# A change to a kernel

A Trainium2 kernel in raw Bass. Each change is traced through the code before it is run; then its result is given, and at the end why.

## The inputs

From the reference program:

~~~python
kernel_name = 'mk_hybrid_d2_jaxref_r8_187ce4'
~~~

The reference program's inputs, by name, type and shape:

~~~text
L0_attn_a_X: float32 [4, 512, 128]
L0_attn_a_Wq: float32 [128, 1024]
L0_attn_a_Wk: float32 [128, 256]
L0_attn_a_Wv: float32 [128, 256]
L0_attn_a_Wpost: float32 [1024, 128]
L0_attn_b_Wq: float32 [128, 256]
L0_attn_b_Wk: float32 [128, 256]
L0_attn_b_Wv: float32 [128, 128]
L0_attn_b_Wo: float32 [128, 128]
L0_attn_b_lambda_q1: float32 [8]
L0_attn_b_lambda_k1: float32 [8]
L0_attn_b_lambda_q2: float32 [8]
L0_attn_b_lambda_k2: float32 [8]
L0_attn_b_gamma: float32 [128]
L0_attn_b_beta: float32 [128]
L0_ffn_W_r: float32 [128, 128]
L0_ffn_W_k: float32 [128, 128]
L0_ffn_W_v: float32 [128, 128]
L0_ffn_mu_r: float32 [128]
L0_ffn_mu_k: float32 [128]
L1_attn_a_cpe1_w: float32 [128, 1, 3]
L1_attn_a_cpe1_b: float32 [128]
L1_attn_a_norm1_g: float32 [128]
L1_attn_a_norm1_b: float32 [128]
L1_attn_a_in_w: float32 [128, 128]
L1_attn_a_in_b: float32 [128]
L1_attn_a_actp_w: float32 [128, 128]
L1_attn_a_actp_b: float32 [128]
L1_attn_a_dwc_w: float32 [128, 1, 3]
L1_attn_a_dwc_b: float32 [128]
L1_attn_a_qk_w: float32 [128, 256]
L1_attn_a_qk_b: float32 [256]
L1_attn_a_lepe_w: float32 [128, 1, 3]
L1_attn_a_lepe_b: float32 [128]
L1_attn_a_out_w: float32 [128, 128]
L1_attn_a_out_b: float32 [128]
L1_attn_a_cpe2_w: float32 [128, 1, 3]
L1_attn_a_cpe2_b: float32 [128]
L1_attn_a_norm2_g: float32 [128]
L1_attn_a_norm2_b: float32 [128]
L1_attn_a_fc1_w: float32 [128, 512]
L1_attn_a_fc1_b: float32 [512]
L1_attn_a_fc2_w: float32 [512, 128]
L1_attn_a_fc2_b: float32 [128]
L1_attn_b_wq_w: float32 [128, 128]
L1_attn_b_wq_b: float32 [128]
L1_attn_b_wk_w: float32 [128, 128]
L1_attn_b_wk_b: float32 [128]
L1_attn_b_wv_w: float32 [128, 128]
L1_attn_b_wv_b: float32 [128]
L1_attn_b_wo_w: float32 [128, 128]
L1_attn_b_wo_b: float32 [128]
L1_ffn_w_router: float32 [128, 8]
L1_ffn_w_gating: float32 [128, 8]
L1_ffn_w_gate: float32 [8, 128, 512]
L1_ffn_w_up: float32 [8, 128, 512]
L1_ffn_w_down: float32 [8, 512, 128]
~~~

## The kernel

This version passes the check below. Parts that the changes do not touch are left out, as marked.

~~~python
from contextlib import ExitStack
import numpy as np
import concourse.bass as bass
from concourse import mybir
P = 128
C = 128
B = 4
T = 512
N = B * T
NT = N // P
TPC = T // P
HH = 4
D8 = 8
DA = 64
NE = 8
FF = 512
FB = FF // P
UNITS = HH * TPC
SPLIT8 = 3
ROWS8 = SPLIT8 * SPLIT8 * D8
SHIFT8 = 96
NSH = 2 * HH
EPS = 1e-5
F32 = mybir.dt.float32
BF16 = mybir.dt.bfloat16
ALU = mybir.AluOpType
ACT = mybir.ActivationFunctionType
AX = mybir.AxisListType
W_COLS = [
# ... lines 30 to 36 left out
K_COLS = [("ident", 128), ("mean", 128), ("rope", 128), ("ropeT", 128), ("block", 128), ("pick", 6)]
V_COLS = [
# ... lines 39 to 44 left out
LAMBDA_INIT = 0.8 - 0.6 * float(np.exp(-0.3 * 11))
def offsets(cols):
    at, out = 0, {}
    for name, n in cols:
        out[name] = (at, n)
        at += n
    return out, at
def run_groups(eng, ng, body, head=2, tail=2):
    loops = (ng - head - tail) // 3
    for g in range(head):
        body(g, g % 3, g // 3)
    with eng.Fori(0, loops) as t:
        for q in range(head, head + 3):
            body(3 * t + q, q % 3, t + q // 3)
    for g in range(3 * loops + head, ng):
        body(g, g % 3, g // 3)
def build(nc, x_in, wts, cst, vec, moe_w, stack_const, ident_bf, out):
    wofs, wn = offsets(W_COLS)
    kofs, kn = offsets(K_COLS)
    with ExitStack() as ctx:
        def sb(name, shape, dt=F32):
            return ctx.enter_context(nc.sbuf_tensor(name, shape, dt))
        sems = {}
        def sem(name):
            if name not in sems:
                sems[name] = ctx.enter_context(nc.semaphore(name))
            return sems[name]
        def dram(name, shape, dt):
            return nc.dram_tensor(name, shape, dt, kind="Internal").ap()
# ... lines 74 to 84 left out
        pbuf = sb("pbuf", [P, 8, T])
# ... lines 86 to 91 left out
        identb = sb("identb", [P, P], BF16)
        wog = xn[:, 0:6 * P].rearrange("p (m n) -> p m n", m=3)
        osum = sq[:, 0:2 * T].rearrange("p (s t) -> p s t", s=2)
        onorm = std[:, 0:2 * T].rearrange("p (s t) -> p s t", s=2)
        maskrow = sq[:, N // 2:N].bitcast(BF16)
        mx = sb("mx", [P, UNITS])
        shift = sb("shift", [P, TPC, 2, HH], BF16)
# ... lines 99 to 101 left out
        rsum = sb("rsum", [P, UNITS])
        ps = ctx.enter_context(nc.psum_tensor("ps", [P, 8, T], F32))
        def w(name, a=0, n=None):
            o, full = wofs[name]
            return wsb[:, o + a:o + a + (full - a if n is None else n)]
        def k(name):
            o, n = kofs[name]
            return ksb[:, o:o + n]
        def v(name):
            i = V_COLS.index(name)
            return vsb[:, i:i + 1]
        def ch(t, c):
            return t[:, c * T:(c + 1) * T]
        def bf_view(at, n):
            return arena[:, at:at + n // 2].bitcast(BF16)
        st_a = [bf_view(1024 * i, 2048).rearrange("p (h t) -> p h t", h=HH) for i in range(3)]
        st_b = [bf_view(3072 + 1024 * i, 2048).rearrange("p (h t) -> p h t", h=HH) for i in range(3)]
        st_c = [bf_view(6144 + 1024 * i, 2048).rearrange("p (h t) -> p h t", h=HH) for i in range(3)]
        ka = [bf_view(9216 + 256 * i, 512) for i in range(3)]
        va = [arena[:, 9984 + 768 * i:9984 + 768 * (i + 1)].rearrange("p (k n) -> p k n", k=TPC) for i in range(3)]
        vn = [arena[:, 9984 + 512 * i:9984 + 512 * (i + 1)].rearrange("p (k h n) -> p k h n", k=TPC, h=HH)
              for i in range(3)]
# ... lines 124 to 132 left out
        score = [ps[:, i, :] for i in range(2)]
        tscore = [ps[:, 2 + i, :] for i in range(2)]
        o_bank = [ps[:, 4 + i, :] for i in range(2)]
        sh_bank, pr_bank = ps[:, 6, :], ps[:, 7, :]
        block = ctx.enter_context(nc.Block())
        dchain = [0]
        def link(dve, ins):
            dchain[0] += 1
            ins.then_inc(sem("dve_chain"), 1)
            dve.wait_ge(sem("dve_chain"), dchain[0])
        def stage_end(eng, s):
            eng.drain().then_inc(sem("stage_done"), 1)
            eng.wait_ge(sem("stage_done"), 5 * s)
        def ln_pe(pe, i, src, src_ready=None):
# ... lines 147 to 156 left out
            for c in range(B):
# ... lines 158 to 162 left out
                last.then_inc(sem("ln_bc"), 1)
        def ln_act(act, i, dst):
            for c in range(B):
                act.wait_ge(sem("ln_cent"), B * i + c + 1)
                nc.scalar.activation(ch(sq, c), ch(dst, c), ACT.Square).then_inc(sem("ln_sq"), 1)
            for c in range(B):
                act.wait_ge(sem("ln_var"), B * i + c + 1)
                nc.scalar.activation(dev[:, TPC * c:TPC * (c + 1)], bankB[c][:, 0:TPC], ACT.Sqrt, bias=v("eps")) \
                    .then_inc(sem("ln_std"), 1)
        def ln_dve(dve, i, src, dst, g=None, b=None):
            for c in range(B):
                dve.wait_ge(sem("ln_mean"), B * i + c + 1)
                nc.vector.tensor_tensor(ch(dst, c), ch(src, c), bankA[c], ALU.subtract).then_inc(sem("ln_cent"), 1)
            for c in range(B):
                dve.wait_ge(sem("ln_std"), B * i + c + 1)
                nc.vector.reciprocal(rdev[:, TPC * c:TPC * (c + 1)], dev[:, TPC * c:TPC * (c + 1)]) \
                    .then_inc(sem("ln_rec"), 1)
            for c in range(B):
# ... lines 181 to 185 left out
                last.then_inc(sem("ln_out"), 1)
        def conv_dve(dve, dst, src, c, center, left, right, bias):
            d, s = ch(dst, c), ch(src, c)
            link(dve, nc.vector.tensor_scalar(d, s, v(center), v(bias), ALU.mult, ALU.add))
# ... lines 190 to 212 left out
        NQA, NKA = 8, 2
        NPA = NQA + NKA
# ... lines 215 to 282 left out
        NGA = 16
        def aload(sp, g, m):
# ... lines 285 to 288 left out
            sp.dma_start(st_c[m][0:DA], a_k[bass.ds(g, 1), 0].rearrange("g d t -> d g t")
                         .broadcast_to([DA, HH, T])).then_inc(s, 16)
            sp.dma_start(va[m][:, :, DA:2 * DA], a_v[bass.ds(g, 1)].rearrange("g p k d -> (g p) k d")).then_inc(s, 16)
        def a_sp(sp):
            for m in range(3):
# ... lines 294 to 297 left out
            def body(g, m, o):
                if isinstance(g, int) and g + 2 >= NGA:
                    return
                if not (isinstance(g, int) and g == 0):
                    sp.wait_ge(sem("a_av"), UNITS * g)
                aload(sp, g + 2, (m + 2) % 3)
            run_groups(sp, NGA, body)
            sp.wait_ge(sem("a_sel"), 48)
        def a_pe(pe):
            def pass1(m, u, slot):
                h, i = u // TPC, u % TPC
                q = slice(i * P, (i + 1) * P)
                nc.tensor.matmul(score[slot], st_a[m][:, h, q], ka[m], start=True, stop=False)
                nc.tensor.matmul(score[slot], st_b[m][0:DA, h, q], st_c[m][0:DA, h, :], start=False,
                                 stop=True).then_inc(sem("a_s"), 1)
            def values(g, m, u, first):
                h, i = u // TPC, u % TPC
                pe.wait_ge(sem("a_exp"), UNITS * g + u + 1)
                if i == 0 and not (first and h < 2):
                    pe.wait_ge(sem("a_oset"), HH * g + h - 1)
                o = DA if h % 2 == 0 else 0
                nc.tensor.matmul(o_bank[h % 2], va[m][:, i, o:o + P], pbuf[:, u % 4, :], start=(i == 0),
                                 stop=(i == TPC - 1)).then_inc(sem("a_av"), 1)
            def turn_sums(g, pair):
                pe.wait_ge(sem("a_oset"), HH * g + 2 * pair + 2)
                for i in range(TPC):
                    for j in range(2):
                        last = nc.tensor.matmul(sh_bank[:, 2 * i + j:2 * i + j + 1], osum[:, j, i * P:(i + 1) * P],
                                                k("pick")[:, HH + j:HH + j + 1], start=True, stop=True)
                last.then_inc(sem("a_sums"), 1)
            def spread(g, pair):
                pe.wait_ge(sem("a_rec"), 2 * g + pair + 1)
                for i in range(TPC):
                    for j in range(2):
                        last = nc.tensor.matmul(sh_bank[DA * j:DA * j + DA, i * P:(i + 1) * P],
                                                rsum[:, 2 * i + j:2 * i + j + 1].broadcast_to([P, DA]), k("ident"),
                                                start=True, stop=True)
                last.then_inc(sem("a_spread"), 1)
            def project(g, m, pair, first):
                if pair == 0:
                    pe.wait_ge(sem("a_wset"), g + 1)
                    if not first:
                        pe.wait_ge(sem("a_add"), g)
                pe.wait_ge(sem("a_norm"), HH * g + 2 * pair + 2)
                nc.tensor.matmul(pr_bank, wog[:, m, pair * P:(pair + 1) * P], onorm[:, pair, :],
                                 start=(pair == 0), stop=(pair == 1)).then_inc(sem("a_pr"), 1)
            def turn_shift(g):
                pe.wait_ge(sem("a_shift"), g + 1)
                for i in range(TPC):
                    last = nc.tensor.matmul(sh_bank[0:NSH, i * P:(i + 1) * P], shift[:, i, :, :], identb[:, :],
                                            start=True, stop=True)
                last.then_inc(sem("a_turn"), 1)
            pe.wait_ge(sem("a_got0"), 80)
            for u in range(UNITS):
                if u >= 2:
                    pe.wait_ge(sem("a_max"), u - 1)
                pass1(0, u, u % 2)
            turn_shift(0)
            def body(g, m, o):
                first = isinstance(g, int) and g == 0
                last = isinstance(g, int) and g == NGA - 1
                m1 = (m + 1) % 3
                if first:
                    pe.wait_ge(sem("a_sel"), 48)
                    pe.wait_ge(sem("a_ones"), 1)
                if not last:
                    pe.wait_ge(sem(f"a_got{m1}"), 80 * (o + (m + 1) // 3 + 1))
                for u in range(UNITS):
                    h, i = u // TPC, u % TPC
                    if not last:
                        pe.wait_ge(sem("a_max"), UNITS * (g + 1) + u - 1)
                        pass1(m1, u, u % 2)
                    if i == 0:
                        pe.wait_ge(sem("a_shset"), HH * g + h + 1)
                    if not (first and u < 2):
                        pe.wait_ge(sem("a_exp"), UNITS * g + u - 1)
                    q = slice(i * P, (i + 1) * P)
                    nc.tensor.matmul(tscore[u % 2], ka[m][:, q], st_a[m][:, h, :], start=True, stop=False)
                    nc.tensor.matmul(tscore[u % 2], st_c[m][0:DA + NSH, h, q], st_b[m][0:DA + NSH, h, :],
                                     start=False, stop=True).then_inc(sem("a_t"), 1)
                    if u >= 1:
                        values(g, m, u - 1, first)
                    if not first and u == 1:
                        pe.wait_ge(sem("a_shset"), HH * g + HH)
                        turn_sums(g - 1, 1)
                    if not first and u == 3:
                        spread(g - 1, 1)
                    if not first and u == 5:
                        project(g - 1, (m + 2) % 3, 1, first)
                    if u == 10:
                        if first:
                            pe.wait_ge(sem("a_shset"), HH)
                        turn_sums(g, 0)
                    if u == 12:
                        spread(g, 0)
                    if u == 14:
                        project(g, m, 0, first)
                if not last:
                    turn_shift(g + 1)
                values(g, m, UNITS - 1, first)
            run_groups(pe, NGA, body)
            turn_sums(NGA - 1, 1)
            spread(NGA - 1, 1)
            project(NGA - 1, (NGA - 1) % 3, 1, False)
        def a_act(act):
            def shifts(g, m):
                act.wait_ge(sem("a_turn"), g + 1)
                for h in range(HH):
                    nc.scalar.activation(st_b[m][DA:DA + NSH, h, :], sh_bank[0:NSH, :], ACT.Copy) \
                        .then_inc(sem("a_shset"), 1)
            shifts(0, 0)
            def body(g, m, o):
                first = isinstance(g, int) and g == 0
                last = isinstance(g, int) and g == NGA - 1
                def copy_out(h):
                    act.wait_ge(sem("a_av"), UNITS * g + TPC * h + TPC)
                    if not (first and h < 2):
                        act.wait_ge(sem("a_norm"), HH * g + h - 1)
                    nc.scalar.activation(osum[:, h % 2, :], o_bank[h % 2], ACT.Copy).then_inc(sem("a_oset"), 1)
                for u in range(UNITS):
                    act.wait_ge(sem("a_t"), UNITS * g + u + 1)
                    if not (first and u < 4):
                        act.wait_ge(sem("a_av"), UNITS * g + u - 3)
                    nc.scalar.activation(pbuf[:, u % 4, :], tscore[u % 2], ACT.Exp, scale=DA ** -0.5) \
                        .then_inc(sem("a_exp"), 1)
                    if u % TPC == 1 and u > TPC:
                        copy_out(u // TPC - 1)
                if not last:
                    shifts(g + 1, (m + 1) % 3)
                copy_out(HH - 1)
            run_groups(act, NGA, body)
        def a_dve(dve):
            def row_max(n, u):
                dve.wait_ge(sem("a_s"), n)
                h, i = u // TPC, u % TPC
                nc.vector.reduce_max(mx[:, i * HH + h:i * HH + h + 1], score[u % 2], AX.X).then_inc(sem("a_max"), 1)
            def negate(n, g):
                dve.wait_ge(sem("a_max"), n)
                m3 = mx[:, :].rearrange("p (i h) -> p i h", i=TPC)
                nc.vector.tensor_scalar(shift[:, :, 0, :], m3, -1.0, None, ALU.mult).then_inc(sem("a_shift_hi"), 1)
                dve.wait_ge(sem("a_shift_hi"), g + 1)
                nc.vector.scalar_tensor_tensor(shift[:, :, 1, :], m3, -1.0, shift[:, :, 0, :], ALU.mult,
                                               ALU.subtract).then_inc(sem("a_shift"), 1)
            def add(g):
                dve.wait_ge(sem("a_pr"), 2 * g + 2)
                at = (g // HH) * T
                nc.vector.tensor_tensor(x[:, bass.ds(at, T)], x[:, bass.ds(at, T)], pr_bank, ALU.add) \
                    .then_inc(sem("a_add"), 1)
            def recip(g, pair):
                dve.wait_ge(sem("a_sums"), 2 * g + pair + 1)
                nc.vector.reciprocal(rsum[:, 0:2 * TPC], sh_bank[:, 0:2 * TPC]).then_inc(sem("a_rec"), 1)
            def norm(g, pair, first):
                dve.wait_ge(sem("a_spread"), 2 * g + pair + 1)
                if not first:
                    dve.wait_ge(sem("a_pr"), 2 * g + pair - 1)
                for j in range(2):
                    r = slice(DA * j, DA * j + DA)
                    nc.vector.tensor_tensor(onorm[r, pair, :], osum[r, j, :], sh_bank[r, :], ALU.mult) \
                        .then_inc(sem("a_norm"), 1)
            for u in range(UNITS):
                row_max(u + 1, u)
            negate(UNITS, 0)
            def body(g, m, o):
                first = isinstance(g, int) and g == 0
                last = isinstance(g, int) and g == NGA - 1
                for u in range(UNITS):
                    if not last:
                        row_max(UNITS * (g + 1) + u + 1, u)
                    if not first and u == 2:
                        recip(g - 1, 1)
                    if not first and u == 3:
                        norm(g - 1, 1, isinstance(g, int) and g == 1)
                    if not first and u == 5:
                        add(g - 1)
                    if u == 11:
                        recip(g, 0)
                    if u == 12:
                        norm(g, 0, first)
                if not last:
                    negate(UNITS * (g + 2), g + 1)
            run_groups(dve, NGA, body)
            recip(NGA - 1, 1)
            norm(NGA - 1, 1, False)
            add(NGA - 1)
# ... lines 482 to 486 left out
            def body(g, m, o):
                if not (isinstance(g, int) and g < 3):
                    pool.wait_ge(sem("a_pr"), 2 * g - 4)
                kv = g % HH
                nc.gpsimd.tensor_copy(wog[:, m, :], wsb[:, bass.ds(kv * (2 * P) + wofs["a_wpost"][0], 2 * P)]) \
                    .then_inc(sem("a_wset"), 1)
            run_groups(pool, NGA, body, 3, 0)
        class Narrow:
# ... lines 495 to 501 left out
            def s(self, name):
                return sem(f"n_{name}")
            def base(self, name):
                if self.before is None:
                    return 0
                e = self.before
                if name[:3] == "got":
                    return 96 * len(range(int(name[3]), e.ng, 3))
                if name[:3] == "put":
                    return 32 * (e.np // 4)
                once = {"mask": 1, "maskput": 16, "rows": 96, "ones": 1, "vproj": NT, "vset": NT}
                if name in once:
                    return once[name]
                if name in ("proj", "full", "rest", "mid", "hi", "lo"):
                    return e.np
                return e.ng * {"s": UNITS, "max": UNITS, "t": UNITS, "exp": UNITS, "shset": HH, "av": TPC}.get(name, 1)
# ... lines 518 to 647 left out
                def body(g, m, o):
                    if isinstance(g, int) and g + 2 >= self.ng:
                        return
                    if not (isinstance(g, int) and g == 0):
                        sp.wait_ge(self.s("t"), self.base("t") + UNITS * g)
                    self.load(sp, g + 2, (m + 2) % 3)
                run_groups(sp, self.ng, body)
            def main_pe(self, pe):
                def pass1(m, u):
                    i, h = u // HH, u % HH
                    nc.tensor.matmul(score[u % 2], st_a[m][0:ROWS8 + 2, h, i * P:(i + 1) * P],
                                     st_c[m][0:ROWS8 + 2, h, :], start=True, stop=True).then_inc(self.s("s"), 1)
                def values(g, m, i, first):
                    pe.wait_ge(self.s("exp"), self.base("exp") + UNITS * g + HH * (i + 1))
                    if i == 0:
                        pe.wait_ge(self.s("vst"), self.base("vst") + g + 1)
                        if not first:
                            pe.wait_ge(self.s("oset"), self.base("oset") + g)
                    for h in range(HH):
                        last = nc.tensor.matmul(o_bank[0][32 * h:32 * h + 32, :], vn[m][:, i, h, :],
                                                pbuf[:, HH * (i % 2) + h, :], start=(i == 0), stop=(i == TPC - 1))
                    last.then_inc(self.s("av"), 1)
                def turn_sums(g):
                    pe.wait_ge(self.s("oset"), self.base("oset") + g + 1)
                    for i in range(TPC):
                        last = nc.tensor.matmul(o_bank[1][:, HH * i:HH * i + HH], osum[:, 0, i * P:(i + 1) * P],
                                                k("pick")[:, 0:HH], start=True, stop=True)
                    last.then_inc(self.s("sums"), 1)
                def spread(g):
                    pe.wait_ge(self.s("rec"), self.base("rec") + g + 1)
                    for i in range(TPC):
                        for j in range(HH):
                            last = nc.tensor.matmul(o_bank[1][32 * j:32 * j + 32, i * P:(i + 1) * P],
                                                    rsum[:, HH * i + j:HH * i + j + 1].broadcast_to([P, 32]),
                                                    k("ident"), start=True, stop=True)
                    last.then_inc(self.s("spread"), 1)
                def project(g, m, first):
                    pe.wait_ge(self.s("norm"), self.base("norm") + g + 1)
                    if not first:
                        pe.wait_ge(self.s("add"), self.base("add") + g)
                    nc.tensor.matmul(pr_bank, wog[:, m, 0:P], onorm[:, 0, :], start=True, stop=True) \
                        .then_inc(self.s("pr"), 1)
                def turn_shift(g):
                    pe.wait_ge(self.s("shift"), self.base("shift") + g + 1)
                    for i in range(TPC):
                        last = nc.tensor.matmul(sh_bank[0:NSH, i * P:(i + 1) * P], shift[:, i, :, :], identb[:, :],
                                                start=True, stop=True)
                    last.then_inc(self.s("turn"), 1)
                pe.wait_ge(self.s("got0"), self.base("got0") + 96)
                for u in range(UNITS):
                    if u >= 2:
                        pe.wait_ge(self.s("max"), self.base("max") + u - 1)
                    pass1(0, u)
                turn_shift(0)
                def body(g, m, o):
                    first = isinstance(g, int) and g == 0
                    last = isinstance(g, int) and g == self.ng - 1
                    m1 = (m + 1) % 3
                    if not last:
                        pe.wait_ge(self.s(f"got{m1}"), self.base(f"got{m1}") + 96 * (o + (m + 1) // 3 + 1))
                    for u in range(UNITS):
                        i, h = u // HH, u % HH
                        if not last:
                            pe.wait_ge(self.s("max"), self.base("max") + UNITS * (g + 1) + u - 1)
                            pass1(m1, u)
                        if i == 0:
                            pe.wait_ge(self.s("shset"), self.base("shset") + HH * g + h + 1)
                        if not (first and u < 2):
                            pe.wait_ge(self.s("exp"), self.base("exp") + UNITS * g + u - 1)
                        nc.tensor.matmul(tscore[u % 2], st_c[m][0:SHIFT8 + NSH, h, i * P:(i + 1) * P],
                                         st_a[m][0:SHIFT8 + NSH, h, :], start=True, stop=True).then_inc(self.s("t"), 1)
                        if u == 2 and not first:
                            turn_sums(g - 1)
                        if u == 6 and not first:
                            spread(g - 1)
                        if u == 11 and not first:
                            project(g - 1, (m + 2) % 3, isinstance(g, int) and g == 1)
                        if h == 1 and i >= 1:
                            values(g, m, i - 1, first)
                    if not last:
                        turn_shift(g + 1)
                    values(g, m, TPC - 1, first)
                run_groups(pe, self.ng, body)
                turn_sums(self.ng - 1)
                spread(self.ng - 1)
                project(self.ng - 1, (self.ng - 1) % 3, False)
            def main_act(self, act):
                def shifts(g, m):
                    act.wait_ge(self.s("turn"), self.base("turn") + g + 1)
                    for h in range(HH):
                        nc.scalar.activation(st_a[m][SHIFT8:SHIFT8 + NSH, h, :], sh_bank[0:NSH, :], ACT.Copy) \
                            .then_inc(self.s("shset"), 1)
                shifts(0, 0)
                def body(g, m, o):
                    first = isinstance(g, int) and g == 0
                    last = isinstance(g, int) and g == self.ng - 1
                    for u in range(UNITS):
                        act.wait_ge(self.s("t"), self.base("t") + UNITS * g + u + 1)
                        if u % HH == 0 and not (first and u < 2 * HH):
                            act.wait_ge(self.s("av"), self.base("av") + TPC * g + u // HH - 1)
                        nc.scalar.activation(pbuf[:, u % 8, :], tscore[u % 2], ACT.Exp, scale=D8 ** -0.5) \
                            .then_inc(self.s("exp"), 1)
                    if not last:
                        shifts(g + 1, (m + 1) % 3)
                    act.wait_ge(self.s("av"), self.base("av") + TPC * g + TPC)
                    if not first:
                        act.wait_ge(self.s("norm"), self.base("norm") + g)
                    nc.scalar.activation(osum[:, 0, :], o_bank[0], ACT.Copy).then_inc(self.s("oset"), 1)
                run_groups(act, self.ng, body)
            def main_dve(self, dve):
                def row_max(n, u):
                    dve.wait_ge(self.s("s"), self.base("s") + n)
                    nc.vector.reduce_max(mx[:, u:u + 1], score[u % 2], AX.X).then_inc(self.s("max"), 1)
                def negate(n, g):
                    dve.wait_ge(self.s("max"), self.base("max") + n)
                    m3 = mx[:, :].rearrange("p (i h) -> p i h", i=TPC)
                    nc.vector.tensor_scalar(shift[:, :, 0, :], m3, -1.0, None, ALU.mult).then_inc(self.s("shift_hi"), 1)
                    dve.wait_ge(self.s("shift_hi"), self.base("shift_hi") + g + 1)
                    nc.vector.scalar_tensor_tensor(shift[:, :, 1, :], m3, -1.0, shift[:, :, 0, :], ALU.mult,
                                                   ALU.subtract).then_inc(self.s("shift"), 1)
                def recip(g):
                    dve.wait_ge(self.s("sums"), self.base("sums") + g + 1)
                    nc.vector.reciprocal(rsum[:, :], o_bank[1][:, 0:UNITS]).then_inc(self.s("rec"), 1)
                def norm(g, first):
                    dve.wait_ge(self.s("spread"), self.base("spread") + g + 1)
                    if not first:
                        dve.wait_ge(self.s("pr"), self.base("pr") + g)
                    nc.vector.tensor_tensor(onorm[:, 0, :], osum[:, 0, :], o_bank[1], ALU.mult) \
                        .then_inc(self.s("norm"), 1)
                def add(g):
                    dve.wait_ge(self.s("pr"), self.base("pr") + g + 1)
                    at = (g // self.gpb) * T
                    dst = x if self.masked else acc_narrow
                    nc.vector.tensor_tensor(dst[:, bass.ds(at, T)], dst[:, bass.ds(at, T)], pr_bank, ALU.add) \
                        .then_inc(self.s("add"), 1)
                for u in range(UNITS):
                    row_max(u + 1, u)
                negate(UNITS, 0)
                def body(g, m, o):
                    first = isinstance(g, int) and g == 0
                    last = isinstance(g, int) and g == self.ng - 1
                    for u in range(UNITS):
                        if not last:
                            row_max(UNITS * (g + 1) + u + 1, u)
                        if u == 4 and not first:
                            recip(g - 1)
                        if u == 8 and not first:
                            norm(g - 1, isinstance(g, int) and g == 1)
                        if u == 13 and not first:
                            add(g - 1)
                    if not last:
                        negate(UNITS * (g + 2), g + 1)
                run_groups(dve, self.ng, body)
                recip(self.ng - 1)
                norm(self.ng - 1, False)
                add(self.ng - 1)
            def main_pool(self, pool):
                def body(g, m, o):
                    b = g // self.gpb
                    gb = g % self.gpb
                    if not (isinstance(g, int) and g < 3):
                        pool.wait_ge(self.s("pr"), self.base("pr") + g - 2)
                    vt = ub[0]
                    if self.masked:
                        src = vt[:, bass.ds(b * T + gb * (HH * D8), (TPC - 1) * C + HH * D8)]
                        for i in range(TPC):
                            nc.gpsimd.tensor_copy(vn[m][:, i, :, 0:D8],
                                                  src[:, i * C:i * C + HH * D8].rearrange("p (h d) -> p h d", h=HH))
                    else:
                        src = vt[:, bass.ds(b * T + gb * (2 * D8), (TPC - 1) * C + 2 * D8)]
                        for i in range(TPC):
                            for s2 in range(2):
                                nc.gpsimd.tensor_copy(
                                    vn[m][:, i, :, 0:D8].rearrange("p (h s) d -> p h s d", s=2)[:, :, s2, :],
                                    src[:, i * C:i * C + 2 * D8].rearrange("p (h d) -> p h d", h=2))
                    nc.gpsimd.tensor_copy(wog[:, m, 0:P], wsb[:, bass.ds(gb * P + wofs[f"{self.n}_wo"][0], P)]) \
                        .then_inc(self.s("vst"), 1)
# ... lines 825 to 868 left out
        EQ, EK = ub
        KF = pb[0]
        TOK = pb[1]
        KT = [parts_out[:, 2 * j:2 * j + 2, :, :].rearrange("p a b t -> p (a b t)").bitcast(F32)[:, 0:T]
# ... lines 873 to 876 left out
        def sub(t, c):
            return t[:, c * P:(c + 1) * P]
# ... lines 879 to 1033 left out
        NU = NE * FB
# ... lines 1035 to 1110 left out
                def scaled(e):
                    dve.wait_ge(sem("e_w"), cc * NE + e + 1)
                    nc.vector.tensor_tensor(xs[e % 2], xn[:, at], w_bank, ALU.mult).then_inc(sem("e_xs"), 1)
# ... lines 1114 to 1295 left out
def kernel(**inputs):
# ... lines 1297 to 1301 left out
    def narrow(wt, tensors):
        return wt.reshape(C, tensors, 4, HH, D8).transpose(0, 1, 2, 4, 3).reshape(C, -1)
    def narrow_vec(b):
        return b.reshape(4, HH, D8).transpose(0, 2, 1).reshape(-1)
# ... lines 1306 to 1352 left out
    aps = [nc.dram_tensor(n, t.shape, mybir.dt.from_np(t.dtype), kind="ExternalInput").ap() for n, t in arrays.items()]
    out = nc.dram_tensor("out", (B, T, C), F32, kind="ExternalOutput").ap()
    build(nc, *aps, out)
    got = run_bass_kernel_spmd(nc, [arrays], core_ids=[0])
    return got.results[0]["out"]
~~~

## The check

Each version is built for the chip and then run in the instruction-level simulator with its race detector on. The run must end, and the outputs must be finite and agree with the reference within bounds. A version can fail by a data race, a semaphore race, a deadlock, NaN or inf, wrong values, a read of memory that it has not written, or a refusal by the build. The simulator fills memory that was never written with NaN and refuses most reads of bytes that still belong to an earlier tile. The race detector takes semaphore waits and drains, with what follows from them, as order. Queue order serves between TensorE's matmuls and transposes, except in the row-tile case below; on another engine it does not order a compute instruction's write after an earlier compute instruction's read, whatever the distance. It also counts as data races, when nothing orders them, two engines on one PSUM bank and 32-partition quadrant, reads included; two matmuls from different row tiles of one tiling mode into one bank and quadrant; and two Pool instructions in which different Q7 cores both read or both write the same 16 partitions, the cores being counted from each operand's start partition. A wait on an engine's compute instruction covers its earlier compute instructions. Most reads of SBUF or PSUM bytes last written under another tensor's name are refused, padding included.

## Change 1, to the kernel above

~~~diff
--- before.py
+++ after.py
@@ -16,6 +16,8 @@
 FF = 512
 FB = FF // P
 UNITS = HH * TPC
+LEAD_A = 3
+LEAD_N = 6
 SPLIT8 = 3
 ROWS8 = SPLIT8 * SPLIT8 * D8
 SHIFT8 = 96
@@ -134,6 +136,9 @@
         tscore = [ps[:, 2 + i, :] for i in range(2)]
         o_bank = [ps[:, 4 + i, :] for i in range(2)]
         sh_bank, pr_bank = ps[:, 6, :], ps[:, 7, :]
+        n_score = [ps[:, i, :] for i in range(3)]
+        n_tscore = [ps[:, 3 + i, :] for i in range(3)]
+        n_o, n_x = ps[:, 6, :], ps[:, 7, :]
         block = ctx.enter_context(nc.Block())
         dchain = [0]
         def link(dve, ins):
@@ -348,25 +353,26 @@
                                             start=True, stop=True)
                 last.then_inc(sem("a_turn"), 1)
             pe.wait_ge(sem("a_got0"), 80)
-            for u in range(UNITS):
+            for u in range(UNITS + LEAD_A):
                 if u >= 2:
                     pe.wait_ge(sem("a_max"), u - 1)
-                pass1(0, u, u % 2)
-            turn_shift(0)
+                if u == UNITS:
+                    turn_shift(0)
+                    pe.wait_ge(sem("a_got1"), 80)
+                pass1(u // UNITS, u % UNITS, u % 2)
             def body(g, m, o):
                 first = isinstance(g, int) and g == 0
-                last = isinstance(g, int) and g == NGA - 1
-                m1 = (m + 1) % 3
                 if first:
                     pe.wait_ge(sem("a_sel"), 48)
                     pe.wait_ge(sem("a_ones"), 1)
-                if not last:
-                    pe.wait_ge(sem(f"a_got{m1}"), 80 * (o + (m + 1) // 3 + 1))
                 for u in range(UNITS):
                     h, i = u // TPC, u % TPC
-                    if not last:
-                        pe.wait_ge(sem("a_max"), UNITS * (g + 1) + u - 1)
-                        pass1(m1, u, u % 2)
+                    ahead, u1 = 1 + (u + LEAD_A) // UNITS, (u + LEAD_A) % UNITS
+                    if not (isinstance(g, int) and g + ahead >= NGA):
+                        if u1 == 0:
+                            pe.wait_ge(sem(f"a_got{(m + 2) % 3}"), 80 * (o + (m + 2) // 3 + 1))
+                        pe.wait_ge(sem("a_max"), UNITS * (g + ahead) + u1 - 1)
+                        pass1((m + ahead) % 3, u1, u1 % 2)
                     if i == 0:
                         pe.wait_ge(sem("a_shset"), HH * g + h + 1)
                     if not (first and u < 2):
@@ -377,25 +383,27 @@
                                      start=False, stop=True).then_inc(sem("a_t"), 1)
                     if u >= 1:
                         values(g, m, u - 1, first)
-                    if not first and u == 1:
+                    elif not first:
+                        values(g - 1, (m + 2) % 3, UNITS - 1, False)
+                    if not first and u == 3:
                         pe.wait_ge(sem("a_shset"), HH * g + HH)
                         turn_sums(g - 1, 1)
-                    if not first and u == 3:
+                    if not first and u == 5:
                         spread(g - 1, 1)
-                    if not first and u == 5:
+                    if not first and u == 7:
                         project(g - 1, (m + 2) % 3, 1, first)
-                    if u == 10:
+                    if u == 11:
                         if first:
                             pe.wait_ge(sem("a_shset"), HH)
                         turn_sums(g, 0)
-                    if u == 12:
+                    if u == 13:
                         spread(g, 0)
-                    if u == 14:
+                    if u == 15:
                         project(g, m, 0, first)
-                if not last:
-                    turn_shift(g + 1)
-                values(g, m, UNITS - 1, first)
+                        if not (isinstance(g, int) and g == NGA - 1):
+                            turn_shift(g + 1)
             run_groups(pe, NGA, body)
+            values(NGA - 1, (NGA - 1) % 3, UNITS - 1, False)
             turn_sums(NGA - 1, 1)
             spread(NGA - 1, 1)
             project(NGA - 1, (NGA - 1) % 3, 1, False)
@@ -406,26 +414,31 @@
                     nc.scalar.activation(st_b[m][DA:DA + NSH, h, :], sh_bank[0:NSH, :], ACT.Copy) \
                         .then_inc(sem("a_shset"), 1)
             shifts(0, 0)
+            def copy_out(g, h, first):
+                act.wait_ge(sem("a_av"), UNITS * g + TPC * h + TPC)
+                if not (first and h < 2):
+                    act.wait_ge(sem("a_norm"), HH * g + h - 1)
+                nc.scalar.activation(osum[:, h % 2, :], o_bank[h % 2], ACT.Copy).then_inc(sem("a_oset"), 1)
             def body(g, m, o):
                 first = isinstance(g, int) and g == 0
-                last = isinstance(g, int) and g == NGA - 1
-                def copy_out(h):
-                    act.wait_ge(sem("a_av"), UNITS * g + TPC * h + TPC)
-                    if not (first and h < 2):
-                        act.wait_ge(sem("a_norm"), HH * g + h - 1)
-                    nc.scalar.activation(osum[:, h % 2, :], o_bank[h % 2], ACT.Copy).then_inc(sem("a_oset"), 1)
                 for u in range(UNITS):
                     act.wait_ge(sem("a_t"), UNITS * g + u + 1)
                     if not (first and u < 4):
                         act.wait_ge(sem("a_av"), UNITS * g + u - 3)
                     nc.scalar.activation(pbuf[:, u % 4, :], tscore[u % 2], ACT.Exp, scale=DA ** -0.5) \
                         .then_inc(sem("a_exp"), 1)
-                    if u % TPC == 1 and u > TPC:
-                        copy_out(u // TPC - 1)
-                if not last:
+                    if u == 1 and not first:
+                        copy_out(g - 1, 3, False)
+                    if u == 7:
+                        copy_out(g, 0, first)
+                    if u == 9:
+                        copy_out(g, 1, first)
+                    if u == 14:
+                        copy_out(g, 2, first)
+                if not (isinstance(g, int) and g == NGA - 1):
                     shifts(g + 1, (m + 1) % 3)
-                copy_out(HH - 1)
             run_groups(act, NGA, body)
+            copy_out(NGA - 1, 3, False)
         def a_dve(dve):
             def row_max(n, u):
                 dve.wait_ge(sem("a_s"), n)
@@ -438,6 +451,7 @@
                 dve.wait_ge(sem("a_shift_hi"), g + 1)
                 nc.vector.scalar_tensor_tensor(shift[:, :, 1, :], m3, -1.0, shift[:, :, 0, :], ALU.mult,
                                                ALU.subtract).then_inc(sem("a_shift"), 1)
+                dve.wait_ge(sem("a_shift"), g + 1)
             def add(g):
                 dve.wait_ge(sem("a_pr"), 2 * g + 2)
                 at = (g // HH) * T
@@ -454,27 +468,28 @@
                     r = slice(DA * j, DA * j + DA)
                     nc.vector.tensor_tensor(onorm[r, pair, :], osum[r, j, :], sh_bank[r, :], ALU.mult) \
                         .then_inc(sem("a_norm"), 1)
-            for u in range(UNITS):
-                row_max(u + 1, u)
-            negate(UNITS, 0)
+            for u in range(UNITS + LEAD_A):
+                if u == UNITS:
+                    negate(UNITS, 0)
+                row_max(u + 1, u % UNITS)
             def body(g, m, o):
                 first = isinstance(g, int) and g == 0
-                last = isinstance(g, int) and g == NGA - 1
                 for u in range(UNITS):
-                    if not last:
-                        row_max(UNITS * (g + 1) + u + 1, u)
-                    if not first and u == 2:
+                    ahead, u1 = 1 + (u + LEAD_A) // UNITS, (u + LEAD_A) % UNITS
+                    if not (isinstance(g, int) and g + ahead >= NGA):
+                        row_max(UNITS * (g + ahead) + u1 + 1, u1)
+                        if u1 == UNITS - 1:
+                            negate(UNITS * (g + 2), g + 1)
+                    if not first and u == 4:
                         recip(g - 1, 1)
-                    if not first and u == 3:
+                    if not first and u == 6:
                         norm(g - 1, 1, isinstance(g, int) and g == 1)
-                    if not first and u == 5:
+                    if not first and u == 8:
                         add(g - 1)
-                    if u == 11:
+                    if u == 12:
                         recip(g, 0)
-                    if u == 12:
+                    if u == 14:
                         norm(g, 0, first)
-                if not last:
-                    negate(UNITS * (g + 2), g + 1)
             run_groups(dve, NGA, body)
             recip(NGA - 1, 1)
             norm(NGA - 1, 1, False)
@@ -655,7 +670,7 @@
             def main_pe(self, pe):
                 def pass1(m, u):
                     i, h = u // HH, u % HH
-                    nc.tensor.matmul(score[u % 2], st_a[m][0:ROWS8 + 2, h, i * P:(i + 1) * P],
+                    nc.tensor.matmul(n_score[(m + u) % 3], st_a[m][0:ROWS8 + 2, h, i * P:(i + 1) * P],
                                      st_c[m][0:ROWS8 + 2, h, :], start=True, stop=True).then_inc(self.s("s"), 1)
                 def values(g, m, i, first):
                     pe.wait_ge(self.s("exp"), self.base("exp") + UNITS * g + HH * (i + 1))
@@ -664,100 +679,110 @@
                         if not first:
                             pe.wait_ge(self.s("oset"), self.base("oset") + g)
                     for h in range(HH):
-                        last = nc.tensor.matmul(o_bank[0][32 * h:32 * h + 32, :], vn[m][:, i, h, :],
+                        last = nc.tensor.matmul(n_o[32 * h:32 * h + 32, :], vn[m][:, i, h, :],
                                                 pbuf[:, HH * (i % 2) + h, :], start=(i == 0), stop=(i == TPC - 1))
                     last.then_inc(self.s("av"), 1)
                 def turn_sums(g):
                     pe.wait_ge(self.s("oset"), self.base("oset") + g + 1)
+                    if not (isinstance(g, int) and g == self.ng - 1):
+                        pe.wait_ge(self.s("shset"), self.base("shset") + HH * g + 2 * HH)
                     for i in range(TPC):
-                        last = nc.tensor.matmul(o_bank[1][:, HH * i:HH * i + HH], osum[:, 0, i * P:(i + 1) * P],
+                        last = nc.tensor.matmul(n_x[:, HH * i:HH * i + HH], osum[:, 0, i * P:(i + 1) * P],
                                                 k("pick")[:, 0:HH], start=True, stop=True)
                     last.then_inc(self.s("sums"), 1)
                 def spread(g):
                     pe.wait_ge(self.s("rec"), self.base("rec") + g + 1)
                     for i in range(TPC):
                         for j in range(HH):
-                            last = nc.tensor.matmul(o_bank[1][32 * j:32 * j + 32, i * P:(i + 1) * P],
+                            last = nc.tensor.matmul(n_x[32 * j:32 * j + 32, i * P:(i + 1) * P],
                                                     rsum[:, HH * i + j:HH * i + j + 1].broadcast_to([P, 32]),
                                                     k("ident"), start=True, stop=True)
                     last.then_inc(self.s("spread"), 1)
-                def project(g, m, first):
+                def project(g, m):
                     pe.wait_ge(self.s("norm"), self.base("norm") + g + 1)
-                    if not first:
-                        pe.wait_ge(self.s("add"), self.base("add") + g)
-                    nc.tensor.matmul(pr_bank, wog[:, m, 0:P], onorm[:, 0, :], start=True, stop=True) \
+                    nc.tensor.matmul(n_x, wog[:, m, 0:P], onorm[:, 0, :], start=True, stop=True) \
                         .then_inc(self.s("pr"), 1)
                 def turn_shift(g):
                     pe.wait_ge(self.s("shift"), self.base("shift") + g + 1)
                     for i in range(TPC):
-                        last = nc.tensor.matmul(sh_bank[0:NSH, i * P:(i + 1) * P], shift[:, i, :, :], identb[:, :],
+                        last = nc.tensor.matmul(n_x[0:NSH, i * P:(i + 1) * P], shift[:, i, :, :], identb[:, :],
                                                 start=True, stop=True)
                     last.then_inc(self.s("turn"), 1)
                 pe.wait_ge(self.s("got0"), self.base("got0") + 96)
-                for u in range(UNITS):
-                    if u >= 2:
-                        pe.wait_ge(self.s("max"), self.base("max") + u - 1)
-                    pass1(0, u)
-                turn_shift(0)
+                for u in range(UNITS + LEAD_N):
+                    if u >= 3:
+                        pe.wait_ge(self.s("max"), self.base("max") + u - 2)
+                    if u == UNITS:
+                        turn_shift(0)
+                        pe.wait_ge(self.s("got1"), self.base("got1") + 96)
+                    pass1(u // UNITS, u % UNITS)
                 def body(g, m, o):
                     first = isinstance(g, int) and g == 0
-                    last = isinstance(g, int) and g == self.ng - 1
-                    m1 = (m + 1) % 3
-                    if not last:
-                        pe.wait_ge(self.s(f"got{m1}"), self.base(f"got{m1}") + 96 * (o + (m + 1) // 3 + 1))
                     for u in range(UNITS):
                         i, h = u // HH, u % HH
-                        if not last:
-                            pe.wait_ge(self.s("max"), self.base("max") + UNITS * (g + 1) + u - 1)
-                            pass1(m1, u)
+                        ahead, u1 = 1 + (u + LEAD_N) // UNITS, (u + LEAD_N) % UNITS
+                        if not (isinstance(g, int) and g + ahead >= self.ng):
+                            if u1 == 0:
+                                got = f"got{(m + 2) % 3}"
+                                pe.wait_ge(self.s(got), self.base(got) + 96 * (o + (m + 2) // 3 + 1))
+                            pe.wait_ge(self.s("max"), self.base("max") + UNITS * (g + ahead) + u1 - 2)
+                            pass1((m + ahead) % 3, u1)
                         if i == 0:
                             pe.wait_ge(self.s("shset"), self.base("shset") + HH * g + h + 1)
-                        if not (first and u < 2):
-                            pe.wait_ge(self.s("exp"), self.base("exp") + UNITS * g + u - 1)
-                        nc.tensor.matmul(tscore[u % 2], st_c[m][0:SHIFT8 + NSH, h, i * P:(i + 1) * P],
+                        if not (first and u < 3):
+                            pe.wait_ge(self.s("exp"), self.base("exp") + UNITS * g + u - 2)
+                        nc.tensor.matmul(n_tscore[(m + u) % 3], st_c[m][0:SHIFT8 + NSH, h, i * P:(i + 1) * P],
                                          st_a[m][0:SHIFT8 + NSH, h, :], start=True, stop=True).then_inc(self.s("t"), 1)
-                        if u == 2 and not first:
+                        if u == 1 and not first:
+                            values(g - 1, (m + 2) % 3, TPC - 1, False)
+                        if h == 2 and i >= 1:
+                            values(g, m, i - 1, first)
+                        if u == 5 and not first:
                             turn_sums(g - 1)
-                        if u == 6 and not first:
+                        if u == 7 and not first:
                             spread(g - 1)
-                        if u == 11 and not first:
-                            project(g - 1, (m + 2) % 3, isinstance(g, int) and g == 1)
-                        if h == 1 and i >= 1:
-                            values(g, m, i - 1, first)
-                    if not last:
-                        turn_shift(g + 1)
-                    values(g, m, TPC - 1, first)
+                        if u == 10 and not first:
+                            project(g - 1, (m + 2) % 3)
+                        if u == 12 and not (isinstance(g, int) and g == self.ng - 1):
+                            if not first:
+                                pe.wait_ge(self.s("add"), self.base("add") + g)
+                            turn_shift(g + 1)
                 run_groups(pe, self.ng, body)
+                values(self.ng - 1, (self.ng - 1) % 3, TPC - 1, False)
                 turn_sums(self.ng - 1)
                 spread(self.ng - 1)
-                project(self.ng - 1, (self.ng - 1) % 3, False)
+                project(self.ng - 1, (self.ng - 1) % 3)
             def main_act(self, act):
-                def shifts(g, m):
+                def shift_row(g, m, h):
                     act.wait_ge(self.s("turn"), self.base("turn") + g + 1)
-                    for h in range(HH):
-                        nc.scalar.activation(st_a[m][SHIFT8:SHIFT8 + NSH, h, :], sh_bank[0:NSH, :], ACT.Copy) \
-                            .then_inc(self.s("shset"), 1)
-                shifts(0, 0)
+                    nc.scalar.activation(st_a[m][SHIFT8:SHIFT8 + NSH, h, :], n_x[0:NSH, :], ACT.Copy) \
+                        .then_inc(self.s("shset"), 1)
+                for h in range(HH):
+                    shift_row(0, 0, h)
+                def copy_out(g, first):
+                    act.wait_ge(self.s("av"), self.base("av") + TPC * g + TPC)
+                    if not first:
+                        act.wait_ge(self.s("norm"), self.base("norm") + g)
+                    nc.scalar.activation(osum[:, 0, :], n_o, ACT.Copy).then_inc(self.s("oset"), 1)
                 def body(g, m, o):
                     first = isinstance(g, int) and g == 0
-                    last = isinstance(g, int) and g == self.ng - 1
                     for u in range(UNITS):
                         act.wait_ge(self.s("t"), self.base("t") + UNITS * g + u + 1)
                         if u % HH == 0 and not (first and u < 2 * HH):
                             act.wait_ge(self.s("av"), self.base("av") + TPC * g + u // HH - 1)
-                        nc.scalar.activation(pbuf[:, u % 8, :], tscore[u % 2], ACT.Exp, scale=D8 ** -0.5) \
+                        nc.scalar.activation(pbuf[:, u % 8, :], n_tscore[(m + u) % 3], ACT.Exp, scale=D8 ** -0.5) \
                             .then_inc(self.s("exp"), 1)
-                    if not last:
-                        shifts(g + 1, (m + 1) % 3)
-                    act.wait_ge(self.s("av"), self.base("av") + TPC * g + TPC)
-                    if not first:
-                        act.wait_ge(self.s("norm"), self.base("norm") + g)
-                    nc.scalar.activation(osum[:, 0, :], o_bank[0], ACT.Copy).then_inc(self.s("oset"), 1)
+                        if u == 3 and not first:
+                            copy_out(g - 1, isinstance(g, int) and g == 1)
+                        if u >= 14 and not (isinstance(g, int) and g == self.ng - 1):
+                            for h in (0, 1) if u == 14 else (2, 3):
+                                shift_row(g + 1, (m + 1) % 3, h)
                 run_groups(act, self.ng, body)
+                copy_out(self.ng - 1, False)
             def main_dve(self, dve):
-                def row_max(n, u):
+                def row_max(n, m, u):
                     dve.wait_ge(self.s("s"), self.base("s") + n)
-                    nc.vector.reduce_max(mx[:, u:u + 1], score[u % 2], AX.X).then_inc(self.s("max"), 1)
+                    nc.vector.reduce_max(mx[:, u:u + 1], n_score[(m + u) % 3], AX.X).then_inc(self.s("max"), 1)
                 def negate(n, g):
                     dve.wait_ge(self.s("max"), self.base("max") + n)
                     m3 = mx[:, :].rearrange("p (i h) -> p i h", i=TPC)
@@ -765,38 +790,40 @@
                     dve.wait_ge(self.s("shift_hi"), self.base("shift_hi") + g + 1)
                     nc.vector.scalar_tensor_tensor(shift[:, :, 1, :], m3, -1.0, shift[:, :, 0, :], ALU.mult,
                                                    ALU.subtract).then_inc(self.s("shift"), 1)
+                    dve.wait_ge(self.s("shift"), self.base("shift") + g + 1)
                 def recip(g):
                     dve.wait_ge(self.s("sums"), self.base("sums") + g + 1)
-                    nc.vector.reciprocal(rsum[:, :], o_bank[1][:, 0:UNITS]).then_inc(self.s("rec"), 1)
+                    nc.vector.reciprocal(rsum[:, :], n_x[:, 0:UNITS]).then_inc(self.s("rec"), 1)
                 def norm(g, first):
                     dve.wait_ge(self.s("spread"), self.base("spread") + g + 1)
                     if not first:
                         dve.wait_ge(self.s("pr"), self.base("pr") + g)
-                    nc.vector.tensor_tensor(onorm[:, 0, :], osum[:, 0, :], o_bank[1], ALU.mult) \
+                    nc.vector.tensor_tensor(onorm[:, 0, :], osum[:, 0, :], n_x, ALU.mult) \
                         .then_inc(self.s("norm"), 1)
                 def add(g):
                     dve.wait_ge(self.s("pr"), self.base("pr") + g + 1)
                     at = (g // self.gpb) * T
                     dst = x if self.masked else acc_narrow
-                    nc.vector.tensor_tensor(dst[:, bass.ds(at, T)], dst[:, bass.ds(at, T)], pr_bank, ALU.add) \
+                    nc.vector.tensor_tensor(dst[:, bass.ds(at, T)], dst[:, bass.ds(at, T)], n_x, ALU.add) \
                         .then_inc(self.s("add"), 1)
-                for u in range(UNITS):
-                    row_max(u + 1, u)
-                negate(UNITS, 0)
+                for u in range(UNITS + LEAD_N):
+                    if u == UNITS:
+                        negate(UNITS, 0)
+                    row_max(u + 1, u // UNITS, u % UNITS)
                 def body(g, m, o):
                     first = isinstance(g, int) and g == 0
-                    last = isinstance(g, int) and g == self.ng - 1
                     for u in range(UNITS):
-                        if not last:
-                            row_max(UNITS * (g + 1) + u + 1, u)
-                        if u == 4 and not first:
+                        ahead, u1 = 1 + (u + LEAD_N) // UNITS, (u + LEAD_N) % UNITS
+                        if not (isinstance(g, int) and g + ahead >= self.ng):
+                            row_max(UNITS * (g + ahead) + u1 + 1, (m + ahead) % 3, u1)
+                            if u1 == UNITS - 1:
+                                negate(UNITS * (g + 2), g + 1)
+                        if u == 6 and not first:
                             recip(g - 1)
                         if u == 8 and not first:
                             norm(g - 1, isinstance(g, int) and g == 1)
-                        if u == 13 and not first:
+                        if u == 11 and not first:
                             add(g - 1)
-                    if not last:
-                        negate(UNITS * (g + 2), g + 1)
                 run_groups(dve, self.ng, body)
                 recip(self.ng - 1)
                 norm(self.ng - 1, False)
~~~

### Trace

**Step 1, the diff in order.**
- Constants: `LEAD_A = 3`, `LEAD_N = 6`.
- PSUM views: `n_score` is banks 0-2, `n_tscore` banks 3-5, `n_o` bank 6, `n_x` bank 7.
- a_pe: pass1 runs 3 units further ahead. `values` of unit 15 moves to u == 0 of the next group. `turn_sums`, `spread`, `project` and `turn_shift` are re-timed on `sh_bank`/`pr_bank`.
- a_act: `copy_out` takes g, runs at u = 1, 7, 9, 14, and once after the loop.
- a_dve: row_max leads by 3, `negate` gains a wait on `a_shift`, and recip, norm and add move.
- Narrow main_pe: banks rotate by `(m + u) % 3`; sums, spread, projection and turned shifts all share `n_x`. The `add` wait leaves `project` and goes in front of `turn_shift`. `turn_sums` gains a `shset` wait.
- Narrow main_act: shift rows at u = 14 and 15, copy_out at u = 3 of the next group.
- Narrow main_dve: a lead of 6, with the same `negate` wait.

**Step 2, a-stage lead and loads.** The preamble passes units 0..18. At u=16 it does `turn_shift(0)`, then waits `a_got1` 80. In body g, u=13 gives u1=0, ahead=2, and waits for the slot of g+2 with `80 * (o + (m + 2) // 3 + 1)`. For g=0 that is a_got2 ≥ 80, for g=1 a_got0 ≥ 160. The SP issues load g+2 after `a_av >= 16*g`, which PE reaches at u=0 of body g, so the wait is met. That a_av follows every read of group g-1, so the slot is free. `run_groups` with 16 groups loops 2..13 and leaves 14 and 15 as ints. Group 13 reaches 15 at most; 14 skips u ≥ 13; 15 skips all.

**Step 3, mx and shift in the a-stage.** Can row_max of unit 16 overwrite `mx[:,0]` while negate still reads it? Queue order would not cover that write after a read. The new `dve.wait_ge(sem("a_shift"), g + 1)` does. `shift` is rewritten at DVE u=12, after an `a_s` wait on a pass1 that follows turn_shift(g) on PE. That orders it.

**Step 4, a-stage circular waits.** Middle group g: PE u=0 issues values(g-1,15), giving a_av 16g. ACT after exp 1 does copy_out(g-1,3), needing a_norm ≥ 4g-2, produced at DVE u=14 of g-1. PE u=3 turn_sums needs a_oset 4g. DVE u=4 recip, PE u=5 spread, DVE u=6 norm and PE u=7 project follow in that order. Each DVE row_max at u needs only PE's pass1 at the same u, already issued. ACT u=7 copy_out(g,0) needs a_norm 4g-1, available. PE values(g,8) at u=9 needs a_oset 4g+1, available. ACT u=14 needs a_norm 4g+1 from DVE u=14, whose spread came at PE u=13. There is no cycle.

**Step 5, a-stage banks.** `sh_bank`: turn_shift(g+1) at u=15 comes after project's wait `a_norm >= 4g+2`, so norm has read it. turn_sums(g-1,1) waits `a_shset` 4g+4. turn_sums(g,0) at u=11 is behind project(g-1,1) with a_norm 4g. `pr_bank` keeps `a_add >= g` at pair 0, with add(g-1) at DVE u=8. `osum[:,0]` is overwritten by copy_out(g,0) only past a_norm 4g-1. At the end, turn_sums(15,1) is behind the a_norm 62 wait in project(15,0). These close.

**Step 6, narrow rotation.** 16g+u mod 3 equals (g+u) mod 3, so `(m + u) % 3` rotates without a break. Unit N needs N-3 read: `max >= N-2` and `exp >= N-2`. Units 0, 1, 2 of the first group need none. These agree. pbuf halves: exp at u=8 needs av 4g+1, from values(g,0) at PE u=6; exp at u=4 needs av 4g, from PE u=1. Fine.

**Step 7, narrow n_o and loads.** values(g,0) at u=6 waits oset g, from ACT after exp 3. That copy waits av 4g (PE u=1) and norm g-1. The load for g+2 waits t ≥ 16g and its data is wanted at PE u=10. No deadlock. The main_sp start-up and `load` bodies are partly left out.

**Step 8, n_x in a middle group.** Group g, u=0..3: shset reaches 4g+4, so ACT is done with the shifts. u=5 turn_sums(g-1); DVE u=6 recip; u=7 spread behind `rec`; DVE u=8 norm; u=10 project behind `norm`; DVE u=11 add reads `n_x`; u=12 waits `add >= g`, then turn_shift(g+1) writes. Each writer waits for the previous reader. In group 0, turn_shift(1) follows shset 4. Good.

**Step 9, n_x in the last group.** What orders turn_sums(ng-1) after add(ng-2)? In body g = ng-1, u=10 issues project(ng-2) into `n_x`, and DVE add(ng-2) reads `n_x` after `pr >= ng-1`. At u=12 the condition `not (isinstance(g, int) and g == self.ng - 1)` is false, so the nested `pe.wait_ge(self.s("add"), ...)` disappears along with turn_shift. The remaining PE waits are exp for tscore, exp for values(ng-1,1), (ng-1,2) and (ng-1,3), and `oset >= ng`. The new shset wait is skipped for g = ng-1, and there are no `max` waits because pass1 has ended.

**Step 10, is there an indirect path?** `oset` = ng comes from copy_out(ng-1), which waits av and `norm >= ng-1`. That norm is norm(ng-2), issued on DVE before add(ng-2), so it does not cover the add. ACT waits on nothing later from DVE. Pool waits only on `pr`, from PE. The next DVE signal PE takes is `rec` for recip(ng-1), inside spread and so after turn_sums has written. turn_sums(ng-1) therefore writes `n_x[:, 0:16]`, all 128 partitions, with nothing ordering it after DVE's whole-bank read in add(ng-2). In the old code the sums went to `o_bank[1]` and the projection to `pr_bank`, with `add` awaited before the next projection, so this pair did not exist. The Trainium skill's PSUM page asks for semaphore guards by bank and quadrant, since a TensorE write beside a VectorE read there is a collision.

**Step 11, the rest.** add(ng-1) on the same destination columns follows add(ng-2), since project(ng-1) waits norm(ng-1), which covers the earlier add. Narrow negate at u=9 and the shift rows at u=14 are ordered by `s` and `turn`. Views and operands stay legal: the matmuls go to PSUM, and each DVE tensor_tensor takes one PSUM input.

**Step 12, weighing.** The a-stage and the steady narrow loop close. The tail of every narrow run leaves add(ng-2) on bank 7 unordered with turn_sums(ng-1). In time the add probably finishes first, so values would likely be right, but a detector that takes only semaphore waits and drains, with what follows from them, as order between two engines should report it. The forecast is a data race on `n_x`.

Verdict before the run: it fails with a data race (chance of passing: 5 in 100).

### Result

The version failed with a data race.

~~~text
PsumBankConflict: PSUM bank conflict (core 0): PE WRITE(ps) and the earlier DVE READ(ps) both use PSUM bank 7, partitions 0-31, and nothing orders them: the earlier instruction is DVE instruction #1227 and engine PE is only synchronized with DVE instructions through #1226.
Prior Instruction I-5512 : DVE TensorTensor wait:S[n_pr]>=31 out=[dt.float32@u_buf_set+3584:[[4096, 128], [1, 512]]] in=[dt.float32@u_buf_set+3584:[[4096, 128], [1, 512]], dt.float32@ps_set+3584:[[4096, 128], [1, 512]]] op=AluOpType.add  update:S[n_add]++1
Current Instruction I-10210 :  PE Matmult wait:S[n_oset]>=32 out=[dt.float32@ps_set+3584:[[4096, 128], [1, 4]]] in=[dt.float32@ksb_set+640:[[646, 128], [1, 4]], dt.float32@sq_set:[[2048, 128], [1, 128]]] start_tensor_calc=True stop_tensor_calc=True tile_size=(128, 128) tile_position=(0, 0) 
~~~

## Trying a fix

Steps 9 and 10 found this. DVE's `n_pr>=31` instruction is add(30) reading bank 7; PE's `n_oset>=32` matmul is the first of turn_sums(31), with ng = 32. The repair tried makes PE wait for 31 adds after the last body, before those sums.

~~~diff
--- before.py
+++ after.py
@@ -750,4 +750,5 @@
                 run_groups(pe, self.ng, body)
                 values(self.ng - 1, (self.ng - 1) % 3, TPC - 1, False)
+                pe.wait_ge(self.s("add"), self.base("add") + self.ng - 1)
                 turn_sums(self.ng - 1)
                 spread(self.ng - 1)
~~~

The count is base + ng - 1, which add(ng-2) supplies at u == 11 of the last body, needing only project(ng-2), already issued at PE u == 10. So the wait cannot close a circle, and it orders the bank-7 read before turn_sums(ng-1) in every narrow run. Later writers keep their `rec` and `norm` waits. What remains is a second fault in the later stages that the first report hid, but the steps on the a-stage and the banks found none. Chance of passing: 87 in 100.

The patched version passed the check.

The pass confirms that 31 adds before the last group's sums satisfy the detector, and no second fault showed; the patched version was not run on a chip. The patch cures the fault, since the bank is read before it is written again. It takes away only the unordered overlap of add(ng-2) with those sums, which was the fault, and keeps the rest of the change. The printed lines show no other place to mend.

## Why change 1 failed

The deciding rule, in the check's text, is that two engines on one PSUM bank and quadrant need an order, reads included. Before the change the sums went to `o_bank[1]` and the projection to `pr_bank`, and `project` awaited `add` before it wrote again.

On a chip. The Trainium skill's PSUM page says the hardware neither arbitrates nor stalls, so the missing order is real there. Several matmuls and ACT instructions lie between, so the add has likely finished by then; an actual collision was not run.

The trace in hindsight. The forecast was right. Steps 9 and 10 decided it, and the message and the patched version's pass bear them out.

Step 9 has one false item. It lists "(ng-1,1)" among the remaining PE waits after u=10. values(ng-1,1) is issued at u=10 before `project(g - 1, (m + 2) % 3)`, so only values 2 and 3 come later. The conclusion stands.

Step 12's "every narrow run" follows from the code, but the message shows one run. Its destination is in `u_buf`, which likely means `acc_narrow`, whose definition is left out. The patched version's pass fits the closure of the a-stage and the rotation in the simulator. Step 7 left `load` and `main_sp` open, as left out.

To carry over. When separate PSUM uses are merged into one bank and a reader's wait is moved to a later step that is conditional, check the last group, where that step is skipped, for a wait before the next writer of the bank.
